# Decoder block: gated recurrence, cross-attention, causal self-attention, mixture of experts

A Trainium2 kernel in raw Bass, and a series of changes to it. Each change is traced through the code, then its result is given.

The kernel runs its stages in turn: a gated recurrence, query projection, cross-attention, causal self-attention and an expert feed-forward, with activations held in `X` across four batches. Each stage gives every engine its own instruction stream, and within a stage the streams meet only through counting semaphores whose awaited values are computed from batch, chunk and unit indices. Projections split fp32 operands into a high and a low part, and `product3` accumulates three matmuls per chunk in PSUM. In self-attention PE projects q, k and v. The scalar engine copies banks out and rounds high parts, the vector engine shuffles and takes maxima, and pool applies the rotary combination into `rot` and subtracts the low parts of q and k. Thirty-two score units per batch are pipelined through eight PSUM banks that several products share by turns.

## The inputs

The reference program's inputs, by name, type and shape:

~~~text
x: float32 [4, 512, 512]
ctx_2048: float32 [4, 1601, 512]
L0_attn_Wi: float32 [512, 512]
L0_attn_Wf: float32 [512, 512]
L0_attn_Wg: float32 [512, 512]
L0_attn_Wo: float32 [512, 512]
L0_attn_gnorm_w: float32 [512]
L0_xattn_Wq: float32 [512, 512]
L0_xattn_Wk: float32 [512, 512]
L0_xattn_Wv: float32 [512, 512]
L0_ffn_w_ln1: float32 [512]
L0_ffn_wq: float32 [512, 512]
L0_ffn_bq: float32 [512]
L0_ffn_wk: float32 [512, 512]
L0_ffn_bk: float32 [512]
L0_ffn_wv: float32 [512, 512]
L0_ffn_bv: float32 [512]
L0_ffn_wo: float32 [512, 512]
L0_ffn_w_ln2: float32 [512]
L0_ffn_w_router: float32 [512, 8]
L0_ffn_w_gate_e: float32 [8, 512, 352]
L0_ffn_w_up_e: float32 [8, 512, 352]
L0_ffn_w_down_e: float32 [8, 352, 512]
L0_ffn_w_sh_gate: float32 [512, 1408]
L0_ffn_w_sh_up: float32 [512, 1408]
L0_ffn_w_sh_down: float32 [1408, 512]
L0_ffn_w_sh_eg: float32 [512, 1]
~~~

## The kernel

This version passes the check below. Parts that the changes do not touch are left out, as marked.

~~~python
from contextlib import ExitStack
import numpy as np
import concourse.bass as bass
from concourse import mybir
F32 = mybir.dt.float32
F32R = mybir.dt.float32r
BF16 = mybir.dt.bfloat16
ALU = mybir.AluOpType
ACT = mybir.ActivationFunctionType
AX_X = mybir.AxisListType.X
P = 128
B, T, H = 4, 512, 512
KC = H // P
TT = T // P
N = 512
XH, XD = 32, 16
CTX = 1601
CT = -(-CTX // P)
LAST = CTX - (CT - 1) * P
HH = XH // 2
HG = 4
NG = HH // HG
SPLIT_ROWS = 6 * XD
SH, SD = 16, 32
NEXP, MI, SI = 8, 352, 1408
NE = NEXP + SI // MI
IT = [(0, 128), (128, 128), (256, 96)]
class Count:
# ... lines 29 to 34 left out
    def wait(self, n=None):
        self.eng.wait_ge(self.sem, self.base + (self.n if n is None else n))
def apart(eng, sem, value, s_apart):
    eng.wait_ge(sem, value)
    eng.sem_inc(s_apart, 1)
def one(ap):
    return ap.rearrange("p o n -> p (o n)")
class Memory:
# ... lines 43 to 45 left out
    def sb(self, name, shape, dt=F32):
        return self.stack.enter_context(self.nc.sbuf_tensor(self.tag + name, shape, dt))
    def banks(self):
        psum = self.stack.enter_context(self.nc.psum_tensor(self.tag + "psum", [P, 8, N], F32))
        return psum, [psum[:, i, :] for i in range(8)]
    def sem(self, *names):
        got = [self.nc.alloc_semaphore(self.tag + n) for n in names]
        self.sems += got
        return got if len(got) > 1 else got[0]
# ... lines 55 to 59 left out
def identities(nc, ident, ident16):
    with ExitStack() as stack:
# ... lines 62 to 64 left out
        def _(pool):
            for i, t in enumerate((ident, ident16)):
                pool.memset(t[:], 0.0).then_inc(s_id, 1)
                pool.wait_ge(s_id, 2 * i + 1)
                pool.affine_select(out=t[:], in_=t[:], compare_op=ALU.not_equal, fill=1.0, base=0,
                                   pattern=[[-1, P]], channel_multiplier=1).then_inc(s_id, 1)
def product3(pe, out, lhs_hi, lhs_lo, rhs_hi, rhs_lo, chunks, first=True, last=True):
    terms = [(a, b) for c in range(chunks) for a, b in ((lhs_hi, rhs_hi), (lhs_hi, rhs_lo), (lhs_lo, rhs_hi))]
    for i, (a, b) in enumerate(terms):
        c = i // 3
        mm = pe.matmul(out, a(c), b(c), start=first and i == 0, stop=last and i == len(terms) - 1)
    return mm
def layernorm(dve, X, row, stats, mv, ve, rstd, own, s_ve, s_rstd, s_apart, it, tiles=TT):
    for t in range(tiles):
        own.done(dve.bn_stats(stats[:, t, :], one(X[:, bass.ds(row(t), 1), :])))
# ... lines 80 to 89 left out
def hgrn(nc, X, ident, d):
    with ExitStack() as stack:
# ... lines 92 to 132 left out
        def _(sp):
            def load_w(i):
                sp.dma_start(w_raw[i % 2][:], d[order[i]].rearrange("(k p) n -> p k n", p=P)).then_inc(s_w[i], 16)
            def load_x(b):
                src = d["xT"][:, bass.ds(b * T, T)].rearrange("(k p) n -> p k n", p=P)
                sp.dma_start(x_raw[:], src).then_inc(s_x, 16)
            load_w(0)
            load_x(0)
            load_w(1)
            sp.dma_start(gw[:], d["gnorm"]).then_inc(s_gw, 16)
            sp.dma_start(X[:], d["x"].rearrange("(t p) n -> p t n", p=P)).then_inc(s_X, 16)
            for i in (2, 3):
                sp.wait_ge(s_wlo, i - 1)
                load_w(i)
            with sp.Fori(1, B) as b:
                sp.wait_ge(s_xlo, b)
                load_x(b)
        @block.gpsimd
        def _(pool):
            pool.memset(half[:], -0.5).then_inc(s_const, 1)
            pool.wait_ge(s_const, 2)
            with pool.Fori(0, B) as b:
                own = Count(pool, s_pool, b * (KC - 1))
                for t in range(KC):
                    pool.wait_ge(s_o, b * KC + t + 1)
                    if t == 0:
                        pool.wait_ge(s_ss, b + 1)
                        pool.tensor_tensor(sumsq[:, 0, :], o[:, 0, :], o[:, 0, :], ALU.mult).then_inc(s_acc, 1)
                    else:
                        pool.wait_ge(s_acc, b * KC + t)
                        own.done(pool.tensor_tensor(osq[:], o[:, t % 2, :], o[:, t % 2, :], ALU.mult))
                        own.wait()
                        pool.tensor_tensor(sumsq[:, t % 2, :], sumsq[:, (t - 1) % 2, :], osq[:], ALU.add).then_inc(s_acc, 1)
                pool.wait_ge(s_ms, b + 1)
                pool.wait_ge(s_z, b * TT + 1)
                pool.tensor_tensor(rr[:], ms[:], half[:], ALU.pow).then_inc(s_r, 1)
                pool.wait_ge(s_ve, b + 1)
                pool.tensor_tensor(rstd[:], ve[:], half[:], ALU.pow).then_inc(s_rstd, 1)
        @block.scalar
        def _(act):
            def split_hi(i):
                act.wait_ge(s_w[i], 16)
                act.activation(w_hi[i][:], w_raw[i % 2][:], ACT.Copy).then_inc(s_whi, 1)
            def x_split(b):
                act.wait_ge(s_x, b * 16 + 16)
                act.activation(x_hi[:], x_raw[:], ACT.Copy).then_inc(s_xhi, 1)
            split_hi(0)
            x_split(0)
            for i in (1, 2, 3):
                split_hi(i)
            with act.Fori(0, B) as b:
                for t in range(KC):
                    n = b * KC + t
                    for j, (g, s) in enumerate(((0, 1.0), (1, 1.0), (1, -1.0), (2, 1.0))):
                        act.wait_ge(s_gate, n * 3 + g + 1)
                        act.wait_ge(s_free, n + 1)
                        act.activation(sig[:, t % 2, j, :], gate_bank[t % 2][g][:], ACT.Sigmoid, scale=s).then_inc(s_sig, 1)
                    act.wait_ge(s_og, n + 1)
                    act.wait_ge(s_proj, b + 1)
                    act.activation(o_hi[:, t, :], og[:, t % 2, :], ACT.Copy).then_inc(s_ohi, 1)
                with act.If(b < B - 1):
                    act.wait_ge(s_gate, (b * KC + KC) * 3)
                    x_split(b + 1)
        @block.vector
        def _(dve):
# ... lines 198 to 201 left out
            def split_lo(i):
                dve.wait_ge(s_whi, i + 1)
                dve.tensor_tensor(w_lo[i][:], w_raw[i % 2][:], w_hi[i][:], ALU.subtract).then_inc(s_wlo, 1)
            def x_split(b):
                dve.wait_ge(s_xhi, b + 1)
# ... lines 207 to 247 left out
        def _(pe):
            pe.sem_inc(s_ss, 1)
            pe.sem_inc(s_proj, 1)
            pe.wait_ge(s_const, 2)
            with pe.Fori(0, B) as b:
                pe.wait_ge(s_xlo, b + 1)
                for t in range(KC):
                    n = b * KC + t
                    pe.wait_ge(s_free, n + 1)
                    if t == 0:
                        pe.wait_ge(s_z, b * TT + 1)
                    for g in range(3):
                        if t == 0:
                            pe.wait_ge(s_wlo, g + 1)
                        product3(pe, gate_bank[t % 2][g][:],
                                 lambda c: w_hi[g][:, c, t * P:(t + 1) * P], lambda c: w_lo[g][:, c, t * P:(t + 1) * P],
                                 lambda c: x_hi[:, c, :], lambda c: x_lo[:, c, :], KC).then_inc(s_gate, 1)
                pe.wait_ge(s_olo, b * KC + KC)
                pe.wait_ge(s_wlo, 4)
                pe.wait_ge(s_free, b * KC + KC + 1)
                pe.wait_ge(s_acc, b * KC + KC)
                for t in range(TT):
                    last = pe.matmul(ss_bank[:, t:t + 1], sumsq[:, 1, t * P:(t + 1) * P], ones[:], start=t == 0, stop=True, skip_group_check=True)
                last.then_inc(s_ss, 1)
                for t in range(TT):
                    ts = slice(t * P, (t + 1) * P)
                    last = product3(pe, y_bank[t][:], lambda c: o_hi[:, c, ts], lambda c: o_lo[:, c, ts],
                                    lambda c: w_hi[3][:, c, :], lambda c: w_lo[3][:, c, :], KC)
                    last.then_inc(s_y, 1)
                pe.wait_ge(s_y, b * TT + TT)
                pe.sem_inc(s_proj, 1)
def queries(nc, X, Qn, ident, d):
    with ExitStack() as stack:
# ... lines 281 to 299 left out
        def _(sp):
            sp.dma_start(w_raw[:], d["WqT"].rearrange("(k p) n -> p k n", p=P)).then_inc(s_w, 16)
        @block.gpsimd
        def _(pool):
            pool.memset(half[:], -0.5).then_inc(s_const, 1)
            pool.wait_ge(s_const, 1)
            with pool.Fori(0, B) as b:
                for t in range(TT):
                    n = b * TT + t
                    pool.wait_ge(s_ms, n + 3)
                    pool.wait_ge(s_qn, n + 1)
                    pool.tensor_tensor(rr[:, t % 2, :], ms[:, t % 2, :], half[:], ALU.pow).then_inc(s_r, 1)
        @block.scalar
        def _(act):
            act.wait_ge(s_w, 16)
            act.activation(w_hi[:], w_raw[:], ACT.Copy).then_inc(s_whi, 1)
            with act.Fori(0, B) as b:
                apart(act, s_T, b * KC + KC, s_apart)
                act.activation(xs[:], X[:, bass.ds(b * TT, TT), :], ACT.Copy).then_inc(s_xs, 1)
                act.wait_ge(s_q, b * TT + TT)
                for k in range(KC):
                    act.wait_ge(s_T, b * KC + k + 1 + KC)
                    act.activation(x_hi[:, k, :], bank[k][:], ACT.Copy).then_inc(s_hi, 1)
                for t in range(TT):
                    n = b * TT + t
                    act.wait_ge(s_q, n + 1 + TT)
                    act.wait_ge(s_ms, n + 1)
                    act.activation(sq[:, t % 2, :], bank[4 + t % 2][:], ACT.Square).then_inc(s_sq, 1)
        @block.vector
        def _(dve):
            dve.sem_inc(s_qn, 2)
            dve.sem_inc(s_lo, KC)
            dve.sem_inc(s_ms, 2)
            dve.wait_ge(s_whi, 1)
            dve.tensor_tensor(w_lo[:], w_raw[:], w_hi[:], ALU.subtract).then_inc(s_wlo, 1)
            with dve.Fori(0, B) as b:
                own = Count(dve, s_dve, b * TT)
                for k in range(KC):
                    dve.wait_ge(s_hi, b * KC + k + 1)
                    dve.tensor_tensor(x_lo[:, k, :], bank[k][:], x_hi[:, k, :], ALU.subtract).then_inc(s_lo, 1)
                def normalise(t):
                    dve.wait_ge(s_r, b * TT + t + 1)
                    src = bank[4 + t % 2][:].rearrange("p (h e) -> p h e", e=XD)
                    dst = one(Qn[:, bass.ds(b * TT + t, 1), :]).rearrange("p (h e) -> p h e", e=XD)
                    dve.tensor_tensor(dst, src, rr[:, t % 2, :].unsqueeze(2).to_broadcast([P, XH, XD]), ALU.mult).then_inc(s_qn, 1)
                for t in range(TT):
                    dve.wait_ge(s_sq, b * TT + t + 1)
                    own.done(dve.tensor_reduce(red[:], sq[:, t % 2, :].rearrange("p (h e) -> p h e", e=XD), AX_X, ALU.add))
                    own.wait()
                    dve.tensor_scalar(ms[:, t % 2, :], red[:], 1.0 / XD, 1e-6, ALU.mult, ALU.add).then_inc(s_ms, 1)
                    dve.wait_ge(s_ms, b * TT + t + 3)
                    if t:
                        normalise(t - 1)
                normalise(TT - 1)
        @block.tensor
        def _(pe):
            pe.sem_inc(s_T, KC)
            pe.sem_inc(s_q, TT)
            pe.wait_ge(s_wlo, 1)
            with pe.Fori(0, B) as b:
                pe.wait_ge(s_xs, b + 1)
                for k in range(KC):
                    pe.wait_ge(s_lo, b * KC + k + 1)
                    for t in range(TT):
                        tr = pe.transpose(bank[k][:, t * P:(t + 1) * P], xs[:, t, k * P:(k + 1) * P], ident[:])
                    tr.then_inc(s_T, 1)
                pe.wait_ge(s_lo, b * KC + 2 * KC)
                for t in range(TT):
                    ts = slice(t * P, (t + 1) * P)
                    pe.wait_ge(s_qn, b * TT + t + 1)
                    product3(pe, bank[4 + t % 2][:], lambda c: x_hi[:, c, ts], lambda c: x_lo[:, c, ts],
                             lambda c: w_hi[:, c, :], lambda c: w_lo[:, c, :], KC).then_inc(s_q, 1)
def cross_attention(nc, X, Qn, ident, ident16, d):
    HW = HH * XD
    JOBS = TT + CT
    UNITS = 2 * CT
    with ExitStack() as stack:
# ... lines 377 to 428 left out
        SPLIT, PROJECT, SQUARE, NORM, HIGH, MID, EVICT = -1, 0, 1, 3, 4, 5, 6
        STEPS = JOBS + EVICT
# ... lines 431 to 434 left out
        def turned_halves(j):
            for i in range(2):
                src = tr_bank[j % 2][i][:].bitcast(BF16)[0:SPLIT_ROWS, :].rearrange("p (h t) -> p h t", t=P)
                at, to = (j, qT) if j < TT else (j - TT, kT)
                yield to[:, 8 * i:8 * i + 8, at * P:(at + 1) * P], src
        def source(job, b, hf):
            if job < TT:
                ap = one(Qn[:, bass.ds(b * TT + job, 1), bass.ds(hf * HW, HW)])
            else:
                ap = kn[:, job % 2, :]
            return ap.rearrange("p (h e) -> p h e", e=XD)
        @block.sync
        def _(sp):
            def weights(half, n):
                for i in range(2):
                    apart(sp, s_wlo, n * 2 + i + 1, s_apart)
                    sp.dma_start(w_raw[:], d["WkvT"][half].rearrange("o (i k p) n -> i p (o k) n", i=2, p=P)[i]).then_inc(s_w, 16)
            weights(slice(0, 1), 0)
            def body(b, hf, it):
                for n in range(CT):
                    if n == 1:
                        sp.wait_ge(s_pv, it * NG * CT + 1)
                    if n == 0:
                        sp.wait_ge(s_lo, it * CT + 1)
                    if n >= 2:
                        sp.wait_ge(s_lo, it * CT + n)
                    sp.dma_start(c_raw[n % 2], d["ctxT"][bass.ds(b, 1), n].rearrange("o p (k t) -> p (o k) t", k=KC)
                                 ).then_inc(s_c[n % 2], 16)
                weights(bass.ds(1 - hf, 1), it + 1)
            nested(sp, body)
        @block.gpsimd
        def _(pool):
            pool.memset(half[:], -0.5).then_inc(s_const, 1)
            pool.memset(half4[:], -0.5).then_inc(s_const, 1)
            pool.sem_inc(s_wlo, 1)
            pool.wait_ge(s_const, 2)
            def weights(n):
                for i in range(2):
                    ks = slice(i * KC // 2, (i + 1) * KC // 2)
                    apart(pool, s_w, (n * 2 + i) * 16 + 16, s_apart)
                    pool.tensor_copy(w_hi[:, ks], w_raw[:]).then_inc(s_whi, 1)
                    pool.wait_ge(s_whi, n * 2 + i + 1)
                    pool.tensor_tensor(w_lo[:, ks], w_raw[:], w_hi[:, ks], ALU.subtract).then_inc(s_wlo, 1)
            weights(0)
            def body(b, hf, it):
                for n in range(CT):
                    pool.wait_ge(s_ms, it * CT + n + 1)
                    if n >= 3:
                        pool.wait_ge(s_kn, it * CT + n - 2)
                    pool.tensor_tensor(rr[:, n % 3, :], ms[:, n % 3, :], half[:], ALU.pow).then_inc(s_r, 1)
                pool.wait_ge(s_kv, it * CT + CT)
                weights(it + 1)
            def after(b):
                pool.wait_ge(s_ve, b + 1)
                pool.tensor_tensor(rstd[:], ve[:], half4[:], ALU.pow).then_inc(s_rstd, 1)
            nested(pool, body, after)
# ... lines 491 to 598 left out
        def _(pe):
            pe.sem_inc(s_pv, 1)
            pe.wait_ge(s_ones, 4)
            def body(b, hf, it):
                pe.wait_ge(s_wlo, it * 2 + 3)
                for s in range(STEPS):
                    for n, j in tiles(s, PROJECT):
# ... lines 606 to 609 left out
                        product3(pe, kv_bank[n % 4][:], lambda c: c_hi[:, n % 2, c, :], lambda c: c_lo[:, n % 2, c, :],
                                 lambda c: w_hi[:, c, :], lambda c: w_lo[:, c, :], KC).then_inc(s_kv, 1)
                    for j in jobs(s, MID):
                        pe.wait_ge(s_L, it * JOBS + j + 1)
# ... lines 614 to 656 left out
def self_attention(nc, X, x0, ident, ident16, d):
    HPC = P // SD
    PER = 2 * TT
    UNITS = KC * PER
    SCALE = SD ** -0.5
    BLOCKS = TT * (TT + 1) // 2
    with ExitStack() as stack:
        m = Memory(nc, stack, "s_")
        names = ["wq", "wk", "wv", "wo"]
        w_hi = [m.sb(f"w_hi{i}", [P, KC, H], F32R) for i in range(4)]
        w_lo = [m.sb(f"w_lo{i}", [P, KC, H], F32R) for i in range(4)]
        w1 = m.sb("w1", [P, KC])
        bqk = m.sb("bqk", [P, 2, KC])
        bv = m.sb("bv", [P, H])
        cos = m.sb("cos", [P, T])
        sin = m.sb("sin", [P, T])
        h_hi = m.sb("h_hi", [P, KC, T], F32R)
        h_lo = m.sb("h_lo", [P, KC, T], F32R)
        v = m.sb("v", [P, TT, H])
        qk = m.sb("qk", [P, T])
# ... lines 677 to 680 left out
        q_lo = m.sb("q_lo", [P, 2, T], F32R)
        k_hi = m.sb("k_hi", [P, HPC, T], F32R)
        k_lo = m.sb("k_lo", [P, HPC, T], F32R)
        p = m.sb("p", [P, 2, 2, T])
        junk = m.sb("junk", [P, H], BF16)
        pT = m.sb("pT", [P, HPC, BLOCKS * P])
        xs = pT[:, 0:2, :].rearrange("p a n -> p (a n)")[:, 0:TT * H].rearrange("p (t n) -> p t n", t=TT)
        w_raw = pT[:, 2:4, :].rearrange("p a n -> p (a n)")[:, 0:KC * H].rearrange("p (k n) -> p k n", k=KC)
        a_hi = m.sb("a_hi", [P, KC, T], F32R)
        a_lo = m.sb("a_lo", [P, KC, T], F32R)
        neg = m.sb("neg", [P, P], BF16)
        half = m.sb("half", [P, TT])
        ss = m.sb("ss", [P, TT])
        ms = m.sb("ms", [P, TT])
        rr = m.sb("rr", [P, TT])
        top = m.sb("top", [P, 2])
        bias = m.sb("bias", [P, 2, 2])
        rs = m.sb("rs", [P, 2, 2])
        rc = m.sb("rc", [P, 2])
        psum, bank = m.banks()
        s_apart = m.sem("apart")
        sc_banks = [psum[:, 2 * i:2 * i + 2, :] for i in range(2)]
        tr_banks, o_bank, qk_bank = psum[:, 4:6, :], bank[6], bank[7]
        h_bank, out_bank, v_bank = bank[0:4], bank[4:6], (bank[6], bank[5])
        s_const, s_zero, s_ld, s_saved = m.sem("const", "zero", "ld", "saved")
        s_w = m.sem(*[f"w{i}" for i in range(4)])
        s_whi, s_wlo = m.sem("whi", "wlo")
        s_ss, s_ms, s_r, s_xs, s_T, s_hhi, s_hlo = m.sem("ss", "ms", "r", "xs", "T", "hhi", "hlo")
        s_v, s_vs, s_qk, s_qb, s_tc, s_rot, s_turned, s_ts = m.sem("v", "vs", "qk", "qb", "tc", "rot", "turned", "ts")
        s_qhi, s_qlo, s_khi, s_klo = m.sem("qhi", "qlo", "khi", "klo")
        s_sc, s_nb, s_ex, s_pn, s_tr, s_ev, s_top, s_rc = m.sem("sc", "nb", "ex", "pn", "tr", "ev", "top", "rc")
        s_o, s_ahi, s_alo, s_y, s_x = m.sem("o", "ahi", "alo", "y", "x")
        block = stack.enter_context(nc.Block())
        DUE = {0: [(0, 2)], 1: [(0, 3)], 2: [(1, "project q")], 3: [(1, "project k")], 5: [(1, "q"), (1, 0)], 6: [(1, 1)]}
        FIRST = ("project q", "project k", "q", 0, 1, 2, 3)
        NEXT_SQUARES, NEXT_MEAN = UNITS - 6, UNITS - 4
        def chunk_events(n):
            c, r = divmod(n, PER)
            return [(c + dc, what) for dc, what in DUE.get(r, []) if c + dc < KC and (c or dc)]
        def unit(n):
            return n // PER, n // TT % 2, n % TT
        def batches(eng, batch):
            with eng.Fori(0, B - 1) as b:
                batch(b, False)
            batch(B - 1, True)
        @block.sync
        def _(sp):
            for dst, src in ((w1, "w1"), (bqk, "bqk"), (bv, "bv"), (cos, "cos"), (sin, "sin")):
                sp.dma_start(dst[:], d[src]).then_inc(s_ld, 16)
            for i in range(4):
                dst = w_raw if i % 2 else xs
                if i >= 2:
                    sp.wait_ge(s_wlo, i - 1)
                sp.dma_start(dst, d[names[i]].rearrange("(k p) n -> p k n", p=P)).then_inc(s_w[i], 16)
            sp.dma_start(x0.rearrange("p (t n) -> p t n", t=B * TT), X[:]).then_inc(s_saved, 16)
        @block.gpsimd
        def _(pool):
# ... lines 738 to 744 left out
            def inverse_root(b):
                pool.wait_ge(s_ms, b + 1)
                pool.tensor_tensor(rr[:], ms[:], half[:], ALU.pow).then_inc(s_r, 1)
            inverse_root(0)
            def batch(b, last):
                def event(c, what):
                    if what in ("project q", "project k"):
                        i = int(what == "project k")
                        n = b * 2 * KC + 2 * c + i
                        pool.wait_ge(s_qb, n + 1)
                        pool.wait_ge(s_rot, n + 1)
                        if c and i == 0:
                            pool.wait_ge(s_klo, (b * KC + c) * HPC)
                        pool.tensor_tensor(tcos[:], qk[:], cos[:], ALU.mult).then_inc(s_tc, 1)
                        pool.wait_ge(s_turned, n + 1)
                        pool.tensor_tensor(turned[:], turned[:], sin[:], ALU.mult).then_inc(s_ts, 1)
                        pool.wait_ge(s_tc, n + 1)
                        pool.wait_ge(s_ts, n + 1)
                        if c:
                            if i == 0:
                                pool.wait_ge(s_qlo, b * KC + c)
                            else:
                                pool.wait_ge(s_klo, (b * KC + c) * HPC)
                        pool.tensor_tensor(rot[:, i, :], tcos[:], turned[:], ALU.add).then_inc(s_rot, 1)
                    elif what == "q":
                        pool.wait_ge(s_qhi, b * KC + c + 1)
                        pool.tensor_tensor(q_lo[:, c % 2, :], rot[:, 0, :], q_hi[:, c % 2, :], ALU.subtract).then_inc(s_qlo, 1)
                    else:
                        r = slice(32 * what, 32 * what + 32)
                        pool.wait_ge(s_khi, (b * KC + c) * HPC + what + 1)
                        if what:
                            pool.wait_ge(s_klo, (b * KC + c) * HPC + what)
                        else:
                            pool.wait_ge(s_qlo, b * KC + c + 1)
                        pool.tensor_tensor(k_lo[r, what, :], rot[r, 1, :], k_hi[r, what, :], ALU.subtract).then_inc(s_klo, 1)
                for e in FIRST:
                    event(0, e)
                for n in range(UNITS):
                    for e in chunk_events(n):
                        event(*e)
                pool.wait_ge(s_klo, (b + 1) * KC * HPC)
                if not last:
                    inverse_root(b + 1)
            batches(pool, batch)
        @block.scalar
        def _(act):
            for i in range(4):
                act.wait_ge(s_w[i], 16)
                act.activation(w_hi[i][:], w_raw if i % 2 else xs, ACT.Copy).then_inc(s_whi, 1)
            act.wait_ge(s_ld, 80)
            act.wait_ge(s_wlo, 4)
            act.wait_ge(s_zero, 2)
            def squares(b):
                for t in range(TT):
                    act.activation(junk[:], one(X[:, bass.ds(b * TT + t, 1), :]), ACT.Square, accum_out=ss[:, t:t + 1]).then_inc(s_ss, 1)
                    act.wait_ge(s_ss, b * TT + t + 1)
            def normalise(b):
                apart(act, s_r, b + 1, s_apart)
                for t in range(TT):
                    act.activation(xs[:, t, :], one(X[:, bass.ds(b * TT + t, 1), :]), ACT.Copy, scale=rr[:, t:t + 1]).then_inc(s_xs, 1)
                for k in range(KC):
                    act.wait_ge(s_T, b * KC + k + 1)
                    act.activation(h_hi[:, k, :], h_bank[k], ACT.Copy, scale=w1[:, k:k + 1]).then_inc(s_hhi, 1)
            squares(0)
            normalise(0)
            def batch(b, last):
                def event(c, what):
                    if what in ("project q", "project k"):
                        i = what == "project k"
                        n = b * 2 * KC + 2 * c + i
                        act.wait_ge(s_qk, n + 1)
                        act.wait_ge(s_rot, n + 1)
                        act.activation(qk[:], qk_bank, ACT.Identity, bias=bqk[:, int(i), c:c + 1]).then_inc(s_qb, 1)
                    elif what == "q":
                        act.wait_ge(s_rot, b * 2 * KC + 2 * c + 2)
                        act.activation(q_hi[:, c % 2, :], rot[:, 0, :], ACT.Copy).then_inc(s_qhi, 1)
                    else:
                        r = slice(32 * what, 32 * what + 32)
                        act.wait_ge(s_rot, b * 2 * KC + 2 * c + 3)
                        if c:
                            act.wait_ge(s_sc, b * UNITS + (c - 1) * PER + (what // 2 + 1) * TT)
                        act.activation(k_hi[r, what, :], rot[r, 1, :], ACT.Copy).then_inc(s_khi, 1)
                for e in FIRST:
                    event(0, e)
                for n in range(UNITS + 3):
                    if 0 <= (u := n - 2) < UNITS:
# ... lines 831 to 835 left out
                        L = (t + 1) * P
                        act.activation(pT[:, 2 * j:2 * j + 2, at:at + L], tr_banks[:, :, 0:L], ACT.Copy).then_inc(s_ev, 1)
                    if n < UNITS:
                        L = (n % TT + 1) * P
# ... lines 840 to 846 left out
                            event(*e)
                        if n == NEXT_SQUARES:
                            if not last:
                                squares(b + 1)
                    if 0 <= n - 3 < UNITS and (n - 3) % PER == PER - 1:
                        c = (n - 3) // PER
                        act.wait_ge(s_o, b * KC + c + 1)
                        act.activation(a_hi[:, c, :], o_bank, ACT.Copy).then_inc(s_ahi, 1)
                if not last:
                    normalise(b + 1)
            batches(act, batch)
        @block.vector
        def _(dve):
            dve.memset(k_hi[:].bitcast(F32), 0.0).then_inc(s_zero, 1)
            dve.memset(k_lo[:].bitcast(F32), 0.0).then_inc(s_zero, 1)
            dve.sem_inc(s_x, 1)
            for i in range(4):
                dve.wait_ge(s_whi, i + 1)
                dve.tensor_tensor(w_lo[i][:], w_raw if i % 2 else xs, w_hi[i][:], ALU.subtract).then_inc(s_wlo, 1)
            dve.wait_ge(s_ld, 80)
            dve.wait_ge(s_zero, 2)
            dve.wait_ge(s_saved, 16)
            def mean(b):
                dve.wait_ge(s_ss, b * TT + TT)
                dve.tensor_scalar(ms[:], ss[:], 1.0 / H, 1e-6, ALU.mult, ALU.add).then_inc(s_ms, 1)
            def low_parts(b):
                for k in range(KC):
                    dve.wait_ge(s_hhi, b * KC + k + 1)
                    dve.scalar_tensor_tensor(h_lo[:, k, :], h_bank[k], w1[:, k:k + 1], h_hi[:, k, :], ALU.mult, ALU.subtract).then_inc(s_hlo, 1)
            mean(0)
            low_parts(0)
            def batch(b, last):
                def values(t):
                    dve.wait_ge(s_v, b * TT + t + 1)
                    dve.tensor_tensor(v[:, t, :], v_bank[t % 2], bv[:], ALU.add).then_inc(s_vs, 1)
                def shuffle(c, what):
                    n = b * 2 * KC + 2 * c + int(what == "project k")
                    dve.wait_ge(s_rot, n + 1)
                    apart(dve, s_qb, n + 1, s_apart)
                    dve.stream_shuffle(turned[:], qk[:], [(r + SD // 2) % SD for r in range(SD)]).then_inc(s_turned, 1)
                shuffle(0, "project q")
                values(0)
                shuffle(0, "project k")
                for t in range(1, TT):
                    values(t)
                for n in range(UNITS + 4):
                    if n < UNITS:
                        L = (n % TT + 1) * P
                        g = b * UNITS + n
                        dve.wait_ge(s_sc, g + 1)
                        dve.reduce_max(top[:], sc_banks[n % 2][:, :, 0:L], AX_X).then_inc(s_top, 1)
                        dve.wait_ge(s_top, g + 1)
                        if n >= 2:
                            dve.wait_ge(s_ex, 2 * (g - 1))
                        dve.tensor_scalar(bias[:, n % 2, :], top[:], -SCALE, None, ALU.mult).then_inc(s_nb, 1)
                        dve.wait_ge(s_nb, g + 1)
                    if 0 <= (u := n - 1) < UNITS:
                        L = (u % TT + 1) * P
                        g = b * UNITS + u
                        dve.wait_ge(s_ex, 2 * (g + 1))
# ... lines 907 to 911 left out
                    if n < UNITS:
                        for c, what in chunk_events(n - 1) if n else []:
                            if what in ("project q", "project k"):
                                shuffle(c, what)
                        if n == NEXT_MEAN:
                            if not last:
# ... lines 918 to 922 left out
                def residual(t):
                    xt = one(X[:, bass.ds(b * TT + t, 1), :])
                    dve.wait_ge(s_y, b * TT + t + 1)
                    dve.tensor_tensor(xt, xt, out_bank[t % 2], ALU.add).then_inc(s_x, 1)
                residual(0)
                residual(1)
# ... lines 929 to 932 left out
            batches(dve, batch)
        @block.tensor
        def _(pe):
            pe.wait_ge(s_const, 3)
            pe.wait_ge(s_wlo, 4)
            def turn(b):
                for k in range(KC):
                    for t in range(TT):
                        pe.wait_ge(s_xs, b * TT + t + 1)
                        tr = pe.transpose(h_bank[k][:, t * P:(t + 1) * P], xs[:, t, k * P:(k + 1) * P], ident[:])
                    tr.then_inc(s_T, 1)
            turn(0)
            def batch(b, last):
                pe.wait_ge(s_hlo, b * KC + KC)
                h = (lambda c: h_hi[:, c, :], lambda c: h_lo[:, c, :])
                pe.wait_ge(s_x, b * TT + 1)
                def project(c, i):
                    fs = slice(c * P, (c + 1) * P)
                    if c or i:
                        pe.wait_ge(s_qb, b * 2 * KC + 2 * c + i)
                    product3(pe, qk_bank, lambda k: w_hi[i][:, k, fs], lambda k: w_lo[i][:, k, fs], *h, KC).then_inc(s_qk, 1)
                def weighted(c):
                    pe.wait_ge(s_ev, b * UNITS + (c + 1) * PER)
                    if c:
                        pe.wait_ge(s_alo, b * KC + c)
                    for t in range(TT):
                        at = t * (t + 1) // 2
                        for kt in range(t + 1):
                            for j in range(HPC):
                                hd = c * HPC + j
                                mm = pe.matmul(o_bank[32 * j:32 * j + 32, t * P:(t + 1) * P], v[:, kt, hd * SD:(hd + 1) * SD],
                                               pT[:, j, (at + kt) * P:(at + kt + 1) * P], start=kt == 0, stop=kt == t)
                    mm.then_inc(s_o, 1)
                def values(t):
                    ts = slice(t * P, (t + 1) * P)
                    if t >= 2:
                        pe.wait_ge(s_vs, b * TT + t - 1)
                    product3(pe, v_bank[t % 2], lambda c: h_hi[:, c, ts], lambda c: h_lo[:, c, ts],
                             lambda c: w_hi[2][:, c, :], lambda c: w_lo[2][:, c, :], KC).then_inc(s_v, 1)
                project(0, 0)
                values(0)
                project(0, 1)
                for t in range(1, TT):
                    values(t)
                pe.wait_ge(s_vs, b * TT + TT)
                for n in range(UNITS + 2):
                    if n < UNITS:
                        c, pair, t = unit(n)
                        L = (t + 1) * P
                        ts = slice(t * P, L)
                        if pair == 0 and t == 0:
                            pe.wait_ge(s_qlo, b * KC + c + 1)
                        if t == 0:
                            pe.wait_ge(s_klo, (b * KC + c) * HPC + 2 * pair + 2)
                        if n >= 2:
                            pe.wait_ge(s_ex, 2 * (b * UNITS + n - 1))
                        for i in range(2):
                            j = 2 * pair + i
                            out = sc_banks[n % 2][:, i, 0:L]
                            pe.matmul(out, q_hi[:, c % 2, ts], k_hi[:, j, 0:L], start=True, stop=False)
                            pe.matmul(out, q_hi[:, c % 2, ts], k_lo[:, j, 0:L], start=False, stop=False)
                            pe.matmul(sc_banks[n % 2][:, i, ts], ident16[:], neg[:], start=False, stop=False, skip_group_check=True)
                            mm = pe.matmul(out, q_lo[:, c % 2, ts], k_hi[:, j, 0:L], start=False, stop=True)
                        mm.then_inc(s_sc, 1)
                        for c, what in chunk_events(n):
                            if what in ("project q", "project k"):
                                project(c, int(what == "project k"))
                    if 0 <= (u := n - 2) < UNITS:
                        pe.wait_ge(s_pn, b * UNITS + u + 1)
                        if u >= 1:
                            pe.wait_ge(s_ev, b * UNITS + u)
                        for i in range(2):
                            for kt in range(u % TT + 1):
                                ks = slice(kt * P, (kt + 1) * P)
                                tr = pe.transpose(tr_banks[:, i, ks], p[:, u % 2, i, ks], ident[:])
                        tr.then_inc(s_tr, 1)
# ... lines 1009 to 1012 left out
                for t in range(TT):
# ... lines 1014 to 1016 left out
                    product3(pe, out_bank[t % 2], lambda c: a_hi[:, c, ts], lambda c: a_lo[:, c, ts],
                             lambda c: w_hi[3][:, c, :], lambda c: w_lo[3][:, c, :], KC).then_inc(s_y, 1)
                    if t == 1:
                        if not last:
                            turn(b + 1)
            batches(pe, batch)
def moe(nc, X, x0, ident, d, out):
    GU, DN = KC * MI, len(IT) * H
    NR = NEXP + 1
    with ExitStack() as stack:
# ... lines 1027 to 1050 left out
        NTILE = B * TT
# ... lines 1052 to 1074 left out
        NI = len(IT)
        @block.sync
        def _(sp):
            sp.dma_start(w2[:], d["w2"]).then_inc(s_ld, 16)
            sp.dma_start(wr, d["wr"].rearrange("(k p) n -> p k n", p=P)).then_inc(s_ld, 16)
            with sp.Fori(0, B) as b:
                sp.wait_ge(s_add, b + 1)
                sp.dma_start(x_in, x0.rearrange("p (t n) -> p t n", t=B * TT)[:, bass.ds(b * TT, TT), :]).then_inc(s_in, 16)
            sp.wait_ge(s_wr, 1)
            sp.wait_ge(s_T, B * KC + KC)
            with sp.Fori(0, NE) as e:
                sp.wait_ge(s_uplo, e + 1)
                sp.dma_start(up_raw[:], d["up"][bass.ds(e, 1)].rearrange("o p n -> p (o n)").rearrange("p (a k n) -> p a k n", a=2, k=KC)).then_inc(s_up, 16)
                sp.wait_ge(s_dnlo, e + 1)
                sp.dma_start(dn_raw[:], d["dn"][bass.ds(e, 1)].rearrange("o p n -> p (o n)").rearrange("p (i n) -> p i n", i=NI)).then_inc(s_dn, 16)
            with sp.Fori(0, B) as b:
                sp.wait_ge(s_fin, b + 1)
                sp.dma_start(out[bass.ds(b, 1)].rearrange("o (t p) n -> p (o t) n", p=P), X[:, bass.ds(b * TT, TT), :]).then_inc(s_out, 16)
            sp.wait_ge(s_out, 16 * B)
        @block.gpsimd
        def _(pool):
            pool.memset(half[:], -0.5).then_inc(s_const, 1)
            pool.wait_ge(s_const, 1)
            pool.sem_inc(s_add, 1)
            with pool.Fori(0, B) as b:
                pool.wait_ge(s_ms, b + 1)
                pool.tensor_tensor(rr[:], ms[:], half[:], ALU.pow).then_inc(s_r, 1)
                pool.wait_ge(s_xs, b * TT + TT)
                pool.wait_ge(s_in, b * 16 + 16)
                pool.tensor_tensor(X[:, bass.ds(b * TT, TT), :], X[:, bass.ds(b * TT, TT), :], x_in, ALU.add).then_inc(s_add, 1)
            with pool.Fori(0, B) as b:
                pool.wait_ge(s_ve, b + 1)
                pool.tensor_tensor(rstd[:], ve[:], half[:], ALU.pow).then_inc(s_rstd, 1)
        @block.scalar
        def _(act):
            act.wait_ge(s_ld, 32)
            act.activation(wr_hi[:], wr, ACT.Copy).then_inc(s_wrhi, 1)
            with act.Fori(0, B) as b:
# ... lines 1113 to 1118 left out
                for k in range(KC):
                    act.wait_ge(s_T, b * KC + k + 1 + KC)
                    act.activation(h_hi[:, k, bass.ds(b * T, T)], h_bank[k], ACT.Copy, scale=w2[:, k:k + 1]).then_inc(s_hhi, 1)
            act.wait_ge(s_mid, 1)
            act.activation(prob[:], prob[:], ACT.Exp).then_inc(s_ex, 1)
# ... lines 1124 to 1158 left out
        def _(dve):
# ... lines 1160 to 1167 left out
            with dve.Fori(0, B) as b:
                dve.wait_ge(s_ss, b * TT + TT)
                dve.tensor_scalar(ms[:], ss[:], 1.0 / H, 1e-6, ALU.mult, ALU.add).then_inc(s_ms, 1)
                for k in range(KC):
                    dve.wait_ge(s_hhi, b * KC + k + 1)
                    dve.scalar_tensor_tensor(h_lo[:, k, bass.ds(b * T, T)], h_bank[k], w2[:, k:k + 1], h_hi[:, k, bass.ds(b * T, T)], ALU.mult, ALU.subtract).then_inc(s_hlo, 1)
                dve.wait_ge(s_lg, b * 2 + 1)
                dve.tensor_copy(rT[:], rT_bank).then_inc(s_lc, 1)
# ... lines 1176 to 1259 left out
        def _(pe):
# ... lines 1261 to 1263 left out
            with pe.Fori(0, B) as b:
# ... lines 1265 to 1271 left out
                product3(pe, rT_bank, lambda c: wr_hi[:, c, :], lambda c: wr_lo[:, c, :],
                         lambda c: h_hi[:, c, bass.ds(b * T, T)], lambda c: h_lo[:, c, bass.ds(b * T, T)], KC).then_inc(s_lg, 1)
                pe.wait_ge(s_lc, b * 2 + 1)
                for t in range(TT):
# ... lines 1276 to 1278 left out
            with pe.Fori(0, NE // 2) as pair:
                for par in range(2):
# ... lines 1281 to 1294 left out
                    for g in range(B):
                        gs = slice(g * T, (g + 1) * T)
                        for i, (r0, rows) in enumerate(IT):
                            n = e * B * NI + g * NI + i
                            pe.wait_ge(s_a, n + 1)
                            for j in range(2):
                                product3(pe, gu_bank[(g * NI + i) % 2][j][0:rows, :],
                                         lambda c: up_hi[:, par, j, c, r0:r0 + rows], lambda c: up_lo[:, par, j, c, r0:r0 + rows],
                                         lambda c: h_hi[:, c, gs], lambda c: h_lo[:, c, gs], KC).then_inc(s_gu, 1)
                            if i == 0 and g:
                                down(g - 1)
                    down(B - 1)
def program(nc, d, out, stop_after=9):
    with ExitStack() as stack:
        m = Memory(nc, stack)
        X = m.sb("X", [P, B * TT, H])
# ... lines 1311 to 1319 left out
        if stop_after > 2:
            x0 = nc.dram_tensor("x0", (P, B * TT * H), F32).ap()
# ... lines 1322 to 1328 left out
        def _(sp):
            sp.dma_start(out.rearrange("b (t p) n -> p (b t) n", p=P), X[:]).then_inc(s_out, 16)
            sp.wait_ge(s_out, 16)
# ... lines 1332 to 1363 left out
def rotary():
# ... lines 1365 to 1368 left out
    return (np.tile(np.concatenate([cos, cos], 0), (P // SD, 1)).astype(f),
            np.tile(np.concatenate([-sin, sin], 0), (P // SD, 1)).astype(f))
def kernel(**inputs):
# ... lines 1372 to 1375 left out
    d = {k[3:]: nc.dram_tensor(k, v.shape, mybir.dt.from_np(v.dtype), kind="ExternalInput").ap() for k, v in arrays.items()}
    out = nc.dram_tensor("out", (B, T, H), F32, kind="ExternalOutput").ap()
# ... lines 1378 to 1381 left out
~~~

## The check

Each version is built for the chip and then run in the instruction-level simulator with its race detector on. The run must end, and the outputs must be finite and agree with the reference within bounds. A version can fail by a data race (a PSUM bank conflict among them), a semaphore race, a deadlock, NaN or inf, wrong values, a read of memory that it has not written, or a refusal by the build. The simulator fills memory that was never written with NaN and refuses most reads of bytes that still belong to an earlier tile.

## Change 1, to the kernel above

~~~diff
--- before.py
+++ after.py
@@ -447,7 +447,7 @@
         def _(sp):
             def weights(half, n):
                 for i in range(2):
-                    apart(sp, s_wlo, n * 2 + i + 1, s_apart)
+                    sp.wait_ge(s_wlo, n * 2 + i + 1)
                     sp.dma_start(w_raw[:], d["WkvT"][half].rearrange("o (i k p) n -> i p (o k) n", i=2, p=P)[i]).then_inc(s_w, 16)
             weights(slice(0, 1), 0)
             def body(b, hf, it):
@@ -471,7 +471,7 @@
             def weights(n):
                 for i in range(2):
                     ks = slice(i * KC // 2, (i + 1) * KC // 2)
-                    apart(pool, s_w, (n * 2 + i) * 16 + 16, s_apart)
+                    pool.wait_ge(s_w, (n * 2 + i) * 16 + 16)
                     pool.tensor_copy(w_hi[:, ks], w_raw[:]).then_inc(s_whi, 1)
                     pool.wait_ge(s_whi, n * 2 + i + 1)
                     pool.tensor_tensor(w_lo[:, ks], w_raw[:], w_hi[:, ks], ALU.subtract).then_inc(s_wlo, 1)
@@ -701,7 +701,7 @@
         s_apart = m.sem("apart")
         sc_banks = [psum[:, 2 * i:2 * i + 2, :] for i in range(2)]
         tr_banks, o_bank, qk_bank = psum[:, 4:6, :], bank[6], bank[7]
-        h_bank, out_bank, v_bank = bank[0:4], bank[4:6], (bank[6], bank[5])
+        h_bank, out_bank, v_bank = bank[0:4], bank[4:6], bank[6:8]
         s_const, s_zero, s_ld, s_saved = m.sem("const", "zero", "ld", "saved")
         s_w = m.sem(*[f"w{i}" for i in range(4)])
         s_whi, s_wlo = m.sem("whi", "wlo")
@@ -782,7 +782,6 @@
                 for n in range(UNITS):
                     for e in chunk_events(n):
                         event(*e)
-                pool.wait_ge(s_klo, (b + 1) * KC * HPC)
                 if not last:
                     inverse_root(b + 1)
             batches(pool, batch)
@@ -876,7 +875,7 @@
             mean(0)
             low_parts(0)
             def batch(b, last):
-                def values(t):
+                for t in range(TT):
                     dve.wait_ge(s_v, b * TT + t + 1)
                     dve.tensor_tensor(v[:, t, :], v_bank[t % 2], bv[:], ALU.add).then_inc(s_vs, 1)
                 def shuffle(c, what):
@@ -884,11 +883,8 @@
                     dve.wait_ge(s_rot, n + 1)
                     apart(dve, s_qb, n + 1, s_apart)
                     dve.stream_shuffle(turned[:], qk[:], [(r + SD // 2) % SD for r in range(SD)]).then_inc(s_turned, 1)
-                shuffle(0, "project q")
-                values(0)
-                shuffle(0, "project k")
-                for t in range(1, TT):
-                    values(t)
+                for e in ("project q", "project k"):
+                    shuffle(0, e)
                 for n in range(UNITS + 4):
                     if n < UNITS:
                         L = (n % TT + 1) * P
@@ -945,6 +941,13 @@
             def batch(b, last):
                 pe.wait_ge(s_hlo, b * KC + KC)
                 h = (lambda c: h_hi[:, c, :], lambda c: h_lo[:, c, :])
+                for t in range(TT):
+                    ts = slice(t * P, (t + 1) * P)
+                    if t >= 2:
+                        pe.wait_ge(s_vs, b * TT + t - 1)
+                    product3(pe, v_bank[t % 2], lambda c: h_hi[:, c, ts], lambda c: h_lo[:, c, ts],
+                             lambda c: w_hi[2][:, c, :], lambda c: w_lo[2][:, c, :], KC).then_inc(s_v, 1)
+                pe.wait_ge(s_vs, b * TT + TT)
                 pe.wait_ge(s_x, b * TT + 1)
                 def project(c, i):
                     fs = slice(c * P, (c + 1) * P)
@@ -963,18 +966,8 @@
                                 mm = pe.matmul(o_bank[32 * j:32 * j + 32, t * P:(t + 1) * P], v[:, kt, hd * SD:(hd + 1) * SD],
                                                pT[:, j, (at + kt) * P:(at + kt + 1) * P], start=kt == 0, stop=kt == t)
                     mm.then_inc(s_o, 1)
-                def values(t):
-                    ts = slice(t * P, (t + 1) * P)
-                    if t >= 2:
-                        pe.wait_ge(s_vs, b * TT + t - 1)
-                    product3(pe, v_bank[t % 2], lambda c: h_hi[:, c, ts], lambda c: h_lo[:, c, ts],
-                             lambda c: w_hi[2][:, c, :], lambda c: w_lo[2][:, c, :], KC).then_inc(s_v, 1)
                 project(0, 0)
-                values(0)
                 project(0, 1)
-                for t in range(1, TT):
-                    values(t)
-                pe.wait_ge(s_vs, b * TT + TT)
                 for n in range(UNITS + 2):
                     if n < UNITS:
                         c, pair, t = unit(n)
~~~

The change replaces `apart` with plain waits in cross attention's weight loading, drops pool's end-of-batch `s_klo` wait, and moves the value projections, now in `bank[6:8]`, ahead of the first q and k projections. Two things are to be checked: whether every write to banks 6 and 7 follows the last read of their previous contents, and whether the next batch overwrites `rot` only after the last `k_lo` subtraction.

`v_bank` is now banks 6 and 7, shared with `o_bank` and `qk_bank`. PE's third and fourth value products wait for `s_vs` of `b * TT + 1` and `b * TT + 2`, the adds that read the same banks. `pe.wait_ge(s_vs, b * TT + TT)` covers all four adds before `project(0, 0)` writes bank 7 and `weighted(0)` writes bank 6. Across batches, unit 28 (chunk 3, pair 1, t 0) has waited for `s_klo` of `16 * b + 16`. Those subtractions need the last `rot` add, hence the scalar engine's last read of bank 7. Bank 6 was drained into `a_hi` and `a_lo`, which PE's output projections multiply before the next batch. Every write follows its reads.

The last `k_lo` subtraction raises `s_klo` to `16 * b + 16`. Pool's first rotation of the next batch waits for `s_qb` of `8 * b + 9`, which needs PE's next `project(0, 0)`, issued behind unit 28's wait. The `rot` adds follow that subtraction. The plain waits in cross attention keep the semaphores and values that `apart` had.

Verdict: it passes the check.

Result: the version passed the check.

## Change 2, on top of change 1

~~~diff
--- before.py
+++ after.py
@@ -471,7 +471,7 @@
             def weights(n):
                 for i in range(2):
                     ks = slice(i * KC // 2, (i + 1) * KC // 2)
-                    pool.wait_ge(s_w, (n * 2 + i) * 16 + 16)
+                    apart(pool, s_w, (n * 2 + i) * 16 + 16, s_apart)
                     pool.tensor_copy(w_hi[:, ks], w_raw[:]).then_inc(s_whi, 1)
                     pool.wait_ge(s_whi, n * 2 + i + 1)
                     pool.tensor_tensor(w_lo[:, ks], w_raw[:], w_hi[:, ks], ALU.subtract).then_inc(s_wlo, 1)
@@ -782,6 +782,7 @@
                 for n in range(UNITS):
                     for e in chunk_events(n):
                         event(*e)
+                pool.wait_ge(s_klo, (b + 1) * KC * HPC)
                 if not last:
                     inverse_root(b + 1)
             batches(pool, batch)
~~~

The change puts `apart` back around pool's `s_w` wait in `weights` of `cross_attention` and restores pool's `s_klo` wait at the end of each self-attention batch. Two things are to be checked: whether sync's remaining plain wait on `s_wlo` lets `w_raw` be refilled only after pool's last read of it, and whether `s_klo` reaches `(b + 1) * KC * HPC` from events issued before the restored wait.

`pool.sem_inc(s_wlo, 1)` starts `s_wlo` at 1 and each `w_lo` subtraction adds 1. Call a load `m = n * 2 + i`. Sync's `sp.wait_ge(s_wlo, n * 2 + i + 1)` asks for `m + 1`, so subtractions 0 to `m - 1` are complete. Subtraction `m - 1` is pool's last read of the old `w_raw`, because `pool.wait_ge(s_whi, n * 2 + i + 1)` already made it follow the `tensor_copy`. The Trainium skill's DMA page places a semaphore wait on the issuing sequencer before dispatch, so the plain wait holds the refill back.

`HPC` is 4 and `KC` is 4. `FIRST` issues four `k_lo` subtractions for chunk 0. `chunk_events` adds four for each of chunks 1 to 3, the last at `n = 25`. That makes 16 per batch, and all stand before the restored wait on `16 * (b + 1)`. The last one needs `k_hi`, whose `s_sc` wait is `32 * b + 24`. Those scores belong to chunk 2 and need `s_klo` of only `16 * b + 12`. The count is reached with nothing behind the wait required.

Verdict: it passes the check.

Result: the version passed the check.

## Change 3, to the kernel above

~~~diff
--- before.py
+++ after.py
@@ -782,7 +782,6 @@
                 for n in range(UNITS):
                     for e in chunk_events(n):
                         event(*e)
-                pool.wait_ge(s_klo, (b + 1) * KC * HPC)
                 if not last:
                     inverse_root(b + 1)
             batches(pool, batch)
~~~

The change removes pool's wait for `s_klo` to reach `(b + 1) * KC * HPC` at the end of each self-attention batch. Two things are to be checked: whether `inverse_root(b + 1)` rewrites `rr` only after the scalar engine's `normalise(b)` has read it, and whether the next batch's add into `rot[:, 1, :]` follows the last `k_lo` subtraction that reads it.

`normalise(b)` reads `rr[:, t:t + 1]` in four activations, each raising `s_xs`. PE's `turn` waits for each of them before its transposes. `s_T` then admits `h_hi`, `s_hhi` admits `low_parts`, and PE opens the batch with `pe.wait_ge(s_hlo, b * KC + KC)`. Pool's first rotation of batch `b` waits for `s_qb` of `8 * b + 1`, which comes from `project(0, 0)` behind that PE wait. `inverse_root(b + 1)` stands later on pool's stream, so all four reads of `rr` are complete before it is rewritten.

The last `k_lo` subtraction of a batch, chunk 3 with `what` 3, is issued at `n = 25` and brings `s_klo` to `16 * b + 16`. PE's unit 28 is chunk 3, pair 1, `t` 0, and waits for `(b * KC + 3) * HPC + 4`, the same number. The next batch's `project(0, 0)` is behind that wait. It gives `s_qk` of `8 * b + 9`, the scalar engine turns that into `s_qb` of `8 * b + 9`, and pool waits for this before `tcos`. The next add into `rot[:, 1, :]` therefore follows the subtraction without the removed wait.

Verdict: it passes the check.

Result: the version passed the check.

## Change 4, on top of change 1

~~~diff
--- before.py
+++ after.py
@@ -447,7 +447,7 @@
         def _(sp):
             def weights(half, n):
                 for i in range(2):
-                    sp.wait_ge(s_wlo, n * 2 + i + 1)
+                    apart(sp, s_wlo, n * 2 + i + 1, s_apart)
                     sp.dma_start(w_raw[:], d["WkvT"][half].rearrange("o (i k p) n -> i p (o k) n", i=2, p=P)[i]).then_inc(s_w, 16)
             weights(slice(0, 1), 0)
             def body(b, hf, it):
@@ -782,6 +782,7 @@
                 for n in range(UNITS):
                     for e in chunk_events(n):
                         event(*e)
+                pool.wait_ge(s_klo, (b + 1) * KC * HPC)
                 if not last:
                     inverse_root(b + 1)
             batches(pool, batch)
~~~

The change puts `apart` back around sync's `s_wlo` wait in `weights` of `cross_attention` and restores pool's `s_klo` wait at the end of each self-attention batch. Two things are to be checked: whether pool's remaining plain wait on `s_w` holds its `tensor_copy` until `w_raw` has landed, and whether the restored wait's count is reached by `k_lo` subtractions issued before it.

Each load in `weights` raises `s_w` by 16, and pool waits for `(n * 2 + i) * 16 + 16` before copying. The Trainium skill's DMA page says that only the full 16 means that all data has landed, and that two transfers in flight on one semaphore can blur the count. Here load `m = n * 2 + i` waits for `s_wlo` of `m + 1`. With the starting increment of 1, load `m + 1` needs subtraction `m`, which itself follows load `m`. One transfer on `s_w` is in flight at a time, so `16 * m + 16` means that load `m` is in `w_raw` and the `tensor_copy` reads it whole.

In each batch `FIRST` gives chunk 0 its four subtractions. For chunk 3, `DUE` places `what` 0 and 1 at units 21 and 22, and 2 and 3 at units 24 and 25; chunks 1 and 2 have the same pattern 16 and 8 units earlier. That is 16 increments of `s_klo` per batch, equal to `KC * HPC`. All are issued inside `for n in range(UNITS)` or before it, so the wait on `16 * (b + 1)` is met.

Verdict: it passes the check.

Result: the version passed the check.

## Change 5, on top of change 1

~~~diff
--- before.py
+++ after.py
@@ -782,6 +782,7 @@
                 for n in range(UNITS):
                     for e in chunk_events(n):
                         event(*e)
+                pool.wait_ge(s_klo, (b + 1) * KC * HPC)
                 if not last:
                     inverse_root(b + 1)
             batches(pool, batch)
~~~

The change restores pool's wait for `s_klo` to reach `(b + 1) * KC * HPC` after the unit loop of each self-attention batch. Two things are to be checked: whether the `k_lo` subtractions issued up to that point bring `s_klo` to the awaited count, and whether holding back `inverse_root(b + 1)` leaves no circular wait with the scalar engine's `normalise(b + 1)` on `s_r`.

`KC * HPC` is 16. Pool runs `FIRST`, which holds the four `k_lo` events of chunk 0. `chunk_events` over 32 units yields `what` 0 to 3 for chunks 1, 2 and 3, twelve more. The last comes at `n = 25`, and each raises `s_klo` by 1. After the unit loop of batch `b` pool has issued `16 * (b + 1)` of them, the number awaited.

The scalar engine's `normalise(b + 1)` waits for `s_r` of `b + 2`, which `inverse_root(b + 1)` raises behind the restored wait. That `normalise` stands after the scalar engine's own unit loop, while the last `k_hi` is issued inside it. This `k_hi` waits for `s_rot` of `8 * b + 9`, pool's eighth rotation of the batch, issued at unit 19, and for `s_sc` of `32 * b + 24`. The latter covers chunk 2's scores, which ask PE for `s_klo` of `16 * b + 12`. Neither asks for the new `s_r`. The dependence runs from `k_hi` to `k_lo`, to pool's wait, to `s_r`, to `normalise(b + 1)`, and does not return.

Verdict: it passes the check.

Result: the version passed the check.

## Change 6, to the kernel above

~~~diff
--- before.py
+++ after.py
@@ -859,6 +859,7 @@
         def _(dve):
             dve.memset(k_hi[:].bitcast(F32), 0.0).then_inc(s_zero, 1)
             dve.memset(k_lo[:].bitcast(F32), 0.0).then_inc(s_zero, 1)
+            dve.sem_inc(s_rot, 1)
             dve.sem_inc(s_x, 1)
             for i in range(4):
                 dve.wait_ge(s_whi, i + 1)
~~~

The change adds one increment of `s_rot` by the vector engine at the start of self attention, before its weight splits. Two things are to be checked: whether `qk` and `turned` are overwritten only after pool's previous rotation has finished with them, and whether the scalar engine's `s_rot` waits before `q_hi` and `k_hi` pass only after the matching add into `rot` has completed.

For `n = 0` the scalar engine waits for `s_rot` of 1 before writing `qk`, yet pool's first add needs the `s_qb` that this activation raises. `q_hi` of chunk 0 waits for 2, meaning one add. The passing count therefore starts at 1, and add `n` brings it to `n + 2`. The new `dve.sem_inc(s_rot, 1)` makes it 2 before any add.

For `n = 1`, `project k`, the scalar engine waits for `s_qk` of 2 and `s_rot` of 2. PE's `project(0, 1)` needs only `s_qb` of 1, and `s_rot` is already 2. The `stream_shuffle` of `n = 0` also starts on `s_qb` of 1 and reads all of `qk`. Its way back to the scalar engine is `s_turned`, pool's sine product, the add and `s_rot`, the step now satisfied in advance. The second write of `qk` is unordered against the shuffle's read, and against pool's `tcos` read. `turned` loses its guard in the same way.

`q_hi` would also pass its wait for 2 before the first add into `rot`, but `FIRST` issues `project k` ahead of `q`, so `qk` is met first: a data race.

Verdict: it fails with a data race.

Result: the version failed with a data race.

~~~text
RaceCondition: Single-core race (core 0)
WRITE(s_qk) without proper synchronization with prior op READ(s_qk) which is DVE instruction #1262, but this WRITE is only synchronized with DVE instructions through #1261.
Prior Instruction I-5624 : DVE StreamShuffle out=[dt.float32@s_turned_set:[[512, 128], [1, 512]]] in=[dt.float32@s_qk_set:[[512, 128], [1, 512]]] mask=(16, 17, 18, 19, 20, 21, 22, 23, 24, 25, 26, 27, 28, 29, 30, 31, 0, 1, 2, 3, 4, 5, 6, 7, 8, 9, 10, 11, 12, 13, 14, 15)  update:S[s_turned]++1
Current Instruction I-4882 : ACT Activation wait:S[s_rot]>=R[Activation_tmp_4878] out=[dt.float32@s_qk_set:[[512, 128], [1, 512]]] in=[dt.float32@s_psum_set+3584:[[4096, 128], [1, 512]], dt.float32@s_bqk_set+4:[[8, 128], [1, 1]], 1, 0] func=ActivationFunctionType.Identity  update:S[s_qb]++1
  Fi
~~~
